# A change to a kernel

A Trainium2 kernel in raw Bass. Each change is traced through the code before it is run; then its result is given, and at the end why.

## The inputs

From the reference program:

~~~python
kernel_name = 'mk_early_fusion_d1_tok_img1024_r4_79979d'
~~~

The reference program's inputs, by name, type and shape:

~~~text
x: float32 [16, 3, 96, 96]
txt: float32 [16, 77, 256]
L0_tok_W: float32 [768, 256]
L0_tok_b: float32 [256]
L0_tok_cls_token: float32 [1, 1, 256]
L0_tok_pos_embedding: float32 [1, 37, 256]
L0_tok_gamma: float32 [256]
L0_tok_beta: float32 [256]
L0_attn_W_dq: float32 [128, 256]
L0_attn_W_uq: float32 [256, 128]
L0_attn_W_dkv: float32 [128, 256]
L0_attn_W_uk: float32 [256, 128]
L0_attn_W_uv: float32 [256, 128]
L0_attn_W_o: float32 [256, 256]
L0_ffn_w_gate: float32 [1024, 256]
L0_ffn_w_up: float32 [1024, 256]
L0_ffn_w_down: float32 [256, 1024]
~~~

## The kernel

This version passes the check below. Parts that the changes do not touch are left out, as marked.

~~~python
from contextlib import ExitStack
import concourse.bass as bass
from concourse import mybir
F32 = mybir.dt.float32
BF16 = mybir.dt.bfloat16
ALU = mybir.AluOpType
ACT = mybir.ActivationFunctionType
AX_X = mybir.AxisListType.X
P = 128
BATCH = 16
PAIRS = BATCH // 2
PATCH = 16
SIDE = 6
NPATCH = SIDE * SIDE
IMG = NPATCH + 1
TXT = 77
T = IMG + TXT
E = 256
EK = E // P
PK = 3 * PATCH * PATCH // P
B_AT = 64
ROWS = B_AT + IMG
HEADS = 16
HS = E // HEADS
LAT = 128
BANKS = 4
HPB = HEADS // BANKS
PARTS = 3
COPIES = 8
SHIFT = P - T
INNER = 1024
IK = INNER // P
HALF = INNER // 2
EPS = 1e-5
TINY = 1e-5
QMAX = 127.0
MAGIC = 1.5 * 2.0 ** 23
NEG = -1e30
def fusion_kernel(nc, patches, txt, tok_w, tok_b, cls, pos, gamma, beta, w_dq, w_uqT, w_dkv, w_uk,
                  w_uv, w_oT, w_gateT, w_upT, w_downT, identity, masks, out):
    with ExitStack() as ctx:
        def sb(name, shape, dt=F32):
            return ctx.enter_context(nc.sbuf_tensor(name, shape, dt))
        def psum(name, shape):
            return ctx.enter_context(nc.psum_tensor(name, shape, F32))
        def sem(name):
            return ctx.enter_context(nc.semaphore(name))
        ident = sb("ident", [P, P])
        ident_h = sb("ident_h", [P, P], BF16)
        picks = sb("picks", [P, BANKS + 1, P], BF16)
        mask_sb = sb("mask_sb", [P, 2, T], BF16)
        maxmask = sb("maxmask", [P, 2, HPB, T], BF16)
        w_emb = sb("w_emb", [P, PK, E])
        tokbias = sb("tokbias", [P, E])
        posrow = sb("posrow", [P, E])
# ... lines 56 to 58 left out
        uqT_sb = sb("uqT_sb", [P, E])
        dkv_sb = sb("dkv_sb", [P, E])
        uk_sb = sb("uk_sb", [P, EK, LAT])
        uv_sb = sb("uv_sb", [P, EK, LAT])
# ... lines 63 to 65 left out
        w_qkv = sb("w_qkv", [P, EK, 3 * E])
        wg_f = sb("wg_f", [P, EK * INNER])
        wu_f = sb("wu_f", [P, EK * INNER])
        wd_f = sb("wd_f", [P, IK * E])
        wg = sb("wg", [P, EK, INNER], BF16)
        wu = sb("wu", [P, EK, INNER], BF16)
        wd = sb("wd", [P, IK, E], BF16)
        ones = sb("ones", [P, P])
        eps_t = sb("eps_t", [P, 2])
        w_abs = sb("w_abs", [P, 4])
        w_mean = sb("w_mean", [P, 4])
        w_inv = sb("w_inv", [P, 4])
        w_fac = sb("w_fac", [P, 4])
        nhalf = sb("nhalf", [P, 2])
        h = sb("h", [P, BATCH, E])
        pat = sb("pat", [P, PK, ROWS])
        emb = sb("emb", [P, E])
        embn = sb("embn", [P, E])
        e_st = sb("e_st", [P, 6])
# ... lines 85 to 94 left out
        rest = sb("rest", [P, 2, 2 * E])
        stT = sb("stT", [P, 2, 2, 8 * T + SHIFT], BF16)
        vone = sb("vone", [P, 2, HEADS, HS + 1])
        nmax = sb("nmax", [P, HEADS])
        nmax_r = sb("nmax_r", [P, HEADS])
        nmax_p = sb("nmax_p", [P, HPB, BANKS, PARTS], BF16)
        prob = sb("prob", [P, BANKS, 4, T])
        rsum = sb("rsum", [P, HEADS])
        y = sb("y", [P, E])
# ... lines 104 to 114 left out
        ga = sb("ga", [P, 2, HALF])
        hid = sb("hid", [P, INNER])
        hq = sb("hq", [P, INNER])
        hqb = sb("hqb", [P, INNER], BF16)
        hT = sb("hT", [P, IK, T], BF16)
        res = sb("res", [P, 2, E])
        S_ps = psum("S_ps", [P, BANKS, 512])
        G_ps = psum("G_ps", [P, 512])
        U_ps = psum("U_ps", [P, 512])
        M0 = psum("M0", [P, 512])
        M1 = psum("M1", [P, 512])
        fT_ps = G_ps[:, :].bitcast(BF16)
        D_ps = U_ps[:, 0:E]
        emb_ps = M0[:, 0:E]
        St_ps = S_ps[:].rearrange("p j n -> p (j n)").bitcast(BF16).rearrange("p (j n) -> p j n", j=BANKS)
        M1_h = M1[:, :].bitcast(BF16)
        Y_ps = M0[:, 0:HEADS * (HS + 1)].rearrange("p (h d) -> p h d", h=HEADS)
        ld_const = sem("ld_const")
        ld_tok = sem("ld_tok")
        ld_row = sem("ld_row")
        ld_attn = sem("ld_attn")
        ld_ffn = sem("ld_ffn")
        ld_txt = sem("ld_txt")
        ld_pat = sem("ld_pat")
        stored = sem("stored")
        set_dve = sem("set_dve")
        set_pool = sem("set_pool")
        zero_rows = sem("zero_rows")
        wq_ps = sem("wq_ps")
        wq_sb = sem("wq_sb")
        keff_ps = sem("keff_ps")
        keff_sb = sem("keff_sb")
        wkv_ps = sem("wkv_ps")
        wkv_sb = sem("wkv_sb")
        wabs = sem("wabs")
        wsum = sem("wsum")
        wscale = sem("wscale")
        wstep = sem("wstep")
        wternary = sem("wternary")
        s_emb_ps = sem("s_emb_ps")
        s_emb = sem("s_emb")
        s_est = sem("s_est")
        s_emv = sem("s_emv")
        s_eve = sem("s_eve")
        s_ers = sem("s_ers")
        s_embn = sem("s_embn")
        s_embg = sem("s_embg")
# ... lines 162 to 201 left out
        s_ga = sem("s_ga")
        s_hid = sem("s_hid")
        s_hs = sem("s_hs")
        s_hq = sem("s_hq")
        s_hqb = sem("s_hqb")
        s_hT_ps = sem("s_hT_ps")
        s_hT = sem("s_hT")
        s_d_ps = sem("s_d_ps")
        s_res = sem("s_res")
        N_CONST, N_TOK, N_ROW, N_ATTN, N_FFN, N_TXT = 80, 16, 96, 96, 48, 48
        ZERO_ROWS = 2
        def hrow(i, x, a=0, b=T):
            return h[a:b, bass.ds(i * 2 + x, 1), :].rearrange("p o e -> p (o e)")
        block = ctx.enter_context(nc.Block())
        @block.sync
        def _(sp):
            sp.dma_start(pat[:], patches[0]).then_inc(ld_pat, 16)
            sp.dma_start(w_emb[:], tok_w.rearrange("(k p) e -> p k e", p=P)).then_inc(ld_tok, 16)
            sp.dma_start(ident[:], identity).then_inc(ld_const, 16)
            sp.dma_start(dq_sb[:], w_dq).then_inc(ld_attn, 16)
            sp.dma_start(uqT_sb[:], w_uqT).then_inc(ld_attn, 16)
            sp.dma_start(dkv_sb[:], w_dkv).then_inc(ld_attn, 16)
            sp.dma_start(uk_sb[:], w_uk.rearrange("(k p) e -> p k e", p=P)).then_inc(ld_attn, 16)
            sp.dma_start(uv_sb[:], w_uv.rearrange("(k p) e -> p k e", p=P)).then_inc(ld_attn, 16)
            sp.dma_start(oT_sb[:], w_oT.rearrange("(k p) e -> p k e", p=P)).then_inc(ld_attn, 16)
            sp.dma_start(wg_f[:].rearrange("p (k e) -> p k e", k=EK),
                         w_gateT.rearrange("(k p) e -> p k e", p=P)).then_inc(ld_ffn, 16)
            sp.dma_start(wu_f[:].rearrange("p (k e) -> p k e", k=EK),
                         w_upT.rearrange("(k p) e -> p k e", p=P)).then_inc(ld_ffn, 16)
            sp.dma_start(wd_f[:].rearrange("p (k e) -> p k e", k=IK),
                         w_downT.rearrange("(k p) e -> p k e", p=P)).then_inc(ld_ffn, 16)
            def load_patches(i):
                sp.wait_ge(s_emb_ps, i)
                sp.dma_start(pat[:], patches[bass.ds(i, 1)].rearrange("o p k r -> (o p) k r"))\
                    .then_inc(ld_pat, 16)
            def store(i):
                sp.wait_ge(s_res, i * 2 + 1)
                sp.dma_start(out[bass.ds(i * 2, 1)].rearrange("o t e -> (o t) e"), res[0:T, 0])\
                    .then_inc(stored, 16)
                sp.wait_ge(s_res, i * 2 + 2)
                o = out[bass.ds(i * 2 + 1, 1)].rearrange("o t e -> (o t) e")
                sp.dma_start(o[IMG:IMG + B_AT], res[0:B_AT, 1]).then_inc(stored, 16)
                sp.dma_start(o[0:IMG], res[B_AT:ROWS, 1]).then_inc(stored, 16)
                sp.dma_start(o[ROWS:T], res[ROWS:T, 1]).then_inc(stored, 16)
            load_patches(1)
            load_patches(2)
            with sp.Fori(1, PAIRS - 2) as i:
                load_patches(i + 2)
                store(i - 1)
            for i in range(PAIRS - 2, PAIRS + 1):
                store(i - 1)
            sp.wait_ge(stored, PAIRS * 64)
        @block.gpsimd
        def _(pool):
            pool.memset(tokbias[:], 0.0).then_inc(zero_rows, 1)
            pool.memset(posrow[:], 0.0).then_inc(zero_rows, 1)
            pool.memset(nhalf[:], -0.5).then_inc(set_pool, 1)
            pool.memset(ones[:], 1.0).then_inc(set_pool, 1)
            pool.memset(stT[:], 0.0).then_inc(set_pool, 1)
            pool.memset(vone[:], 1.0).then_inc(set_pool, 1)
            pool.memset(eps_t[:], EPS).then_inc(set_pool, 1)
            pool.wait_ge(set_pool, 5)
            def embed(i):
                pool.wait_ge(s_emv, i + 1)
                pool.tensor_tensor(e_ve[0:ROWS], e_mv[0:ROWS, 1:2], eps_t[0:ROWS, 0:1], ALU.add).then_inc(s_eve, 1)
                pool.wait_ge(s_eve, i + 1)
                pool.tensor_tensor(e_rs[0:ROWS], e_ve[0:ROWS], nhalf[0:ROWS, 0:1], ALU.pow).then_inc(s_ers, 1)
            def ln1(i):
                pool.wait_ge(s_amv, i * 2 + 2)
                pool.tensor_tensor(a_ve[0:T], a_mv[0:T, :, 1], eps_t[0:T], ALU.add).then_inc(s_ave, 1)
                pool.wait_ge(s_ave, i + 1)
                pool.tensor_tensor(a_rs[0:T], a_ve[0:T], nhalf[0:T], ALU.pow).then_inc(s_ars, 1)
            def part_c(i, x):
                n = i * 2 + x
                pool.wait_ge(s_partb, n * 2 + 2)
                r = rest[0:T, x].rearrange("p (s h o d) -> p s h o d", s=2, h=HEADS, o=1)
                pool.tensor_tensor(stk[0:T, x, 0, :, 6:8], r[:, 0].broadcast_to([T, HEADS, 2, HS]),
                                   stk[0:T, x, 0, :, 3:4].broadcast_to([T, HEADS, 2, HS]),
                                   ALU.subtract).then_inc(s_partc, 1)
                pool.tensor_tensor(stk[0:T, x, 1, :, 2:6:3], r[:, 1].broadcast_to([T, HEADS, 2, HS]),
                                   stk[0:T, x, 1, :, 1:2].broadcast_to([T, HEADS, 2, HS]),
                                   ALU.subtract).then_inc(s_partc, 1)
            def ln2(i, x):
                pool.wait_ge(s_fmv, i * 2 + x + 1)
                pool.tensor_tensor(f_ve[0:T], f_mv[0:T, 1:2], eps_t[0:T, 0:1], ALU.add).then_inc(s_fve, 1)
                pool.wait_ge(s_fve, i * 2 + x + 1)
                pool.tensor_tensor(f_rs[0:T], f_ve[0:T], nhalf[0:T, 0:1], ALU.pow).then_inc(s_frs, 1)
            def iteration(i, last=False):
                part_c(i, 0)
                part_c(i, 1)
                if i is not 0:
                    ln2(i - 1, 1)
                if not last:
                    embed(i + 1)
                    ln1(i + 1)
                ln2(i, 0)
            embed(0)
            ln1(0)
            iteration(0)
            with pool.Fori(1, PAIRS - 1) as i:
                iteration(i)
            iteration(PAIRS - 1, last=True)
            ln2(PAIRS - 1, 1)
        @block.scalar
        def _(act):
            act.dma_start(ident_h[:], masks[:, 0:P]).then_inc(ld_const, 16)
            act.dma_start(picks[:], masks[:, P:P * (BANKS + 2)].rearrange("p (m t) -> p m t", t=P)).then_inc(ld_const, 16)
            m = masks[:, P * (BANKS + 2):].rearrange("p (x m t) -> p x m t", x=2, t=T)
            act.dma_start(mask_sb[:], m[:, :, 0]).then_inc(ld_const, 16)
            act.dma_start(maxmask[:], m[:, :, 1:]).then_inc(ld_const, 16)
            act.wait_ge(zero_rows, ZERO_ROWS)
            for at in (0, B_AT):
                act.dma_start(tokbias[at:at + 1], cls[0]).then_inc(ld_row, 16)
                act.dma_start(tokbias[at + 1:at + IMG],
                              tok_b.rearrange("(o e) -> o e", o=1).broadcast_to([NPATCH, E])).then_inc(ld_row, 16)
                act.dma_start(posrow[at:at + IMG], pos[0]).then_inc(ld_row, 16)
            act.dma_start(gam[:], gamma.rearrange("(o e) -> o e", o=1).broadcast_to([P, E])).then_inc(ld_tok, 16)
            act.dma_start(bet[:], beta.rearrange("(o e) -> o e", o=1).broadcast_to([P, E])).then_inc(ld_tok, 16)
            hp = h[:].rearrange("p (i x) e -> p i x e", x=2)
            tp = txt.rearrange("(i x) t e -> t i x e", x=2)
            act.dma_start(hp[IMG:T, :, 0], tp[:, :, 0]).then_inc(ld_txt, 16)
            act.dma_start(hp[0:B_AT, :, 1], tp[0:B_AT, :, 1]).then_inc(ld_txt, 16)
            act.dma_start(hp[ROWS:T, :, 1], tp[B_AT:TXT, :, 1]).then_inc(ld_txt, 16)
            act.wait_ge(wq_ps, 1)
            act.activation(w_qkv[:, :, 0:E], G_ps[:].rearrange("p (k e) -> p k e", k=EK), ACT.Copy,
                           scale=HS ** -0.5).then_inc(wq_sb, 1)
            act.copy(wqT[:].rearrange("p k e -> p (k e)"), U_ps[:]).then_inc(wq_sb, 1)
            act.wait_ge(keff_ps, 1)
            act.copy(kv_eff[:], G_ps[:]).then_inc(keff_sb, 1)
            act.wait_ge(wkv_ps, 1)
            act.copy(w_qkv[:, 0, E:3 * E], U_ps[:]).then_inc(wkv_sb, 1)
            act.wait_ge(wkv_ps, 2)
            act.copy(w_qkv[:, 1, E:3 * E], G_ps[:]).then_inc(wkv_sb, 1)
            def evac_xnT(i):
                act.wait_ge(s_xnT_ps, i + 1)
                act.copy(xnT[:].rearrange("p k t -> p (k t)"), M0[:, 0:EK * 2 * T]).then_inc(s_xnT, 1)
            def part_a(i, x):
                act.wait_ge(s_qk_ps, i * 2 + x + 1)
                q = M1[0:T].rearrange("p (s h o d) -> p s h o d", s=2, h=HEADS, o=1)
                act.copy(stk[0:T, x, 0, :, 0:3], q[:, 0].broadcast_to([T, HEADS, 3, HS])).then_inc(s_parta, 1)
                act.copy(stk[0:T, x, 1, :, 0:7:3], q[:, 1].broadcast_to([T, HEADS, 3, HS])).then_inc(s_parta, 1)
            def part_b(i, x):
                act.wait_ge(s_rest, i * 2 + x + 1)
                r = rest[0:T, x].rearrange("p (s h o d) -> p s h o d", s=2, h=HEADS, o=1)
                act.copy(stk[0:T, x, 0, :, 3:6], r[:, 0].broadcast_to([T, HEADS, 3, HS])).then_inc(s_partb, 1)
                act.copy(stk[0:T, x, 1, :, 1:8:3], r[:, 1].broadcast_to([T, HEADS, 3, HS])).then_inc(s_partb, 1)
            def evac_stack(i, x):
                for n in range(4):
                    act.wait_ge(s_stk_ps, (i * 2 + x) * 4 + n + 1)
                    act.copy(stT[:, n % 2, n // 2, 0:8 * T], St_ps[:, n, 0:8 * T]).then_inc(s_stk, 1)
            def evac_max(i, x):
                act.wait_ge(s_nmT_ps, i * 2 + x + 1)
                act.copy(maxmask[0:BANKS * PARTS, x].rearrange("p c t -> p (c t)"),
                         M1_h[0:BANKS * PARTS, 0:HPB * T]).then_inc(s_nmT, 1)
            def evac_v(i):
                act.wait_ge(s_v_ps, i + 1)
                act.copy(vone[0:T, :, :, 0:HS],
                         M0[0:T].rearrange("p (x h d) -> p x h d", x=2, h=HEADS)).then_inc(s_v, 1)
            def exp(i, x):
                for n in range(2):
                    act.wait_ge(s_st_ps, (i * 2 + x) * 2 + n + 1)
                    if not (i is 0 and x == 0):
                        act.wait_ge(s_y_ps, i * 2 + x)
                    act.activation(prob[0:T, 2 * n:2 * n + 2].rearrange("p g c t -> p g (c t)"),
                                   S_ps[0:T, 2 * n:2 * n + 2, 0:4 * T], ACT.Exp).then_inc(s_prob, 1)
            def tanh(i, x, n):
                act.wait_ge(s_gu_ps, (i * 2 + x) * 2 + n + 1)
                act.activation(th[0:T, n], G_ps[0:T], ACT.Tanh, scale=xs[0:T, 2:3]).then_inc(s_th, 1)
            def evac_hT(i, x):
                act.wait_ge(s_hT_ps, i * 2 + x + 1)
                act.copy(hT[:].rearrange("p k t -> p (k t)"), fT_ps[:, 0:IK * T]).then_inc(s_hT, 1)
            def quant(i, x):
                act.wait_ge(s_hs, (i * 2 + x) * 5 + 4)
                act.activation(hq[0:T], hid[0:T], ACT.Copy, scale=hs[0:T, 4:5], bias=MAGIC).then_inc(s_hq, 1)
            def iteration(i, last=False):
                ffn = i is not 0
                part_b(i, 0)
                part_a(i, 1)
                if ffn:
                    tanh(i - 1, 0, 0)
                evac_v(i)
                part_b(i, 1)
                evac_stack(i, 0)
                if ffn:
                    tanh(i - 1, 0, 1)
                    quant(i - 1, 0)
                evac_max(i, 0)
                exp(i, 0)
                if ffn:
                    evac_hT(i - 1, 0)
                evac_stack(i, 1)
                if not last:
                    evac_xnT(i + 1)
                if ffn:
                    tanh(i - 1, 1, 0)
                    tanh(i - 1, 1, 1)
                evac_max(i, 1)
                exp(i, 1)
                if ffn:
                    quant(i - 1, 1)
                if not last:
                    part_a(i + 1, 0)
                if ffn:
                    evac_hT(i - 1, 1)
            evac_xnT(0)
            part_a(0, 0)
            iteration(0)
            with act.Fori(1, PAIRS - 1) as i:
                iteration(i)
            iteration(PAIRS - 1, last=True)
# ... lines 412 to 414 left out
                quant(PAIRS - 1, x)
                evac_hT(PAIRS - 1, x)
        @block.vector
        def _(dve):
            dve.wait_ge(ld_row, N_ROW)
            dve.tensor_tensor(tokbias[0:ROWS], tokbias[0:ROWS], posrow[0:ROWS], ALU.add).then_inc(set_dve, 1)
            def embed_stats(i):
                dve.wait_ge(s_emb_ps, i + 1)
                dve.tensor_tensor(emb[0:ROWS], emb_ps[0:ROWS], tokbias[0:ROWS], ALU.add).then_inc(s_emb, 1)
                dve.wait_ge(ld_txt, N_TXT)
                dve.wait_ge(s_emb, i + 1)
                dve.bn_stats(e_st[0:ROWS], emb[0:ROWS]).then_inc(s_est, 1)
                dve.wait_ge(ld_txt, N_TXT)
                dve.wait_ge(s_est, i + 1)
                dve.bn_aggr(e_mv[0:ROWS], e_st[0:ROWS]).then_inc(s_emv, 1)
            def embed_norm(i):
                dve.wait_ge(s_ers, i + 1)
                dve.tensor_scalar(embn[0:ROWS], emb[0:ROWS], e_mv[0:ROWS, 0:1], e_rs[0:ROWS, 0:1],
                                  ALU.subtract, ALU.mult).then_inc(s_embn, 1)
                dve.wait_ge(s_embn, i + 1)
                dve.tensor_tensor(emb[0:ROWS], embn[0:ROWS], gam[0:ROWS], ALU.mult).then_inc(s_embg, 1)
                dve.wait_ge(s_embg, i + 1)
                for x, at in ((0, 0), (1, B_AT)):
                    dve.tensor_tensor(hrow(i, x, at, at + IMG), emb[at:at + IMG], bet[at:at + IMG],
                                      ALU.add).then_inc(s_h[x], 1)
            def ln1_stats(i):
                for x in range(2):
                    dve.wait_ge(ld_txt, N_TXT)
                    dve.wait_ge(s_h[x], i + 1)
                    dve.bn_stats(a_st[0:T, x], hrow(i, x)).then_inc(s_ast[x], 1)
                for x in range(2):
                    dve.wait_ge(ld_txt, N_TXT)
                    dve.wait_ge(s_ast[x], i + 1)
                    dve.bn_aggr(a_mv[0:T, x], a_st[0:T, x]).then_inc(s_amv, 1)
            def ln1_norm(i):
                dve.wait_ge(s_ars, i + 1)
                if i is not 0:
                    dve.wait_ge(s_xnT_ps, i)
                for x in range(2):
                    dve.tensor_scalar(xn[0:T, x], hrow(i, x), a_mv[0:T, x, 0:1], a_rs[0:T, x:x + 1],
                                      ALU.subtract, ALU.mult).then_inc(s_xn, 1)
            def take_rest(i, x):
                n = i * 2 + x
                dve.wait_ge(s_parta, n * 2 + 2)
                dve.tensor_tensor(rest[0:T, x].rearrange("p (s h d) -> p s h d", s=2, h=HEADS),
                                  M1[0:T].rearrange("p (s h d) -> p s h d", s=2, h=HEADS),
                                  stk[0:T, x, :, :, 0], ALU.subtract).then_inc(s_rest, 1)
            def row_max(i, x):
                for j in range(BANKS):
                    dve.wait_ge(s_s_ps, (i * 2 + x) * 4 + j + 1)
                    dve.tensor_reduce(nmax[0:T, j * HPB:(j + 1) * HPB],
                                      S_ps[0:T, j, 0:HPB * T].rearrange("p (c k) -> p c k", c=HPB),
                                      AX_X, ALU.max, negate=True).then_inc(s_nmax, 1)
            def split_max(i, x):
                n = i * 2 + x
                dve.wait_ge(s_nmax, n * 4 + 4)
                whole = nmax[0:T].rearrange("p (j c) -> p j c", j=BANKS)
                left = nmax_r[0:T].rearrange("p (j c) -> p j c", j=BANKS)
                a, b, c = (nmax_p[0:T, :, :, k].rearrange("p c j -> p j c") for k in range(PARTS))
                dve.tensor_copy(a, whole).then_inc(s_nmp, 1)
                dve.wait_ge(s_nmp, n * 4 + 1)
                dve.tensor_tensor(left, whole, a, ALU.subtract).then_inc(s_nmp, 1)
                dve.wait_ge(s_nmp, n * 4 + 2)
                dve.tensor_copy(b, left).then_inc(s_nmp, 1)
                dve.wait_ge(s_nmp, n * 4 + 3)
                dve.tensor_tensor(c, left, b, ALU.subtract).then_inc(s_nmp, 1)
            def attn_out(i, x):
                dve.wait_ge(s_y_ps, i * 2 + x + 1)
                dve.reciprocal(rsum[0:T], Y_ps[0:T, :, HS]).then_inc(s_rsum, 1)
                dve.wait_ge(s_rsum, i * 2 + x + 1)
                dve.tensor_tensor(y[0:T].rearrange("p (h d) -> p h d", h=HEADS), Y_ps[0:T, :, 0:HS],
                                  rsum[0:T].rearrange("p (h o) -> p h o", o=1).broadcast_to([T, HEADS, HS]),
                                  ALU.mult).then_inc(s_y, 1)
                dve.wait_ge(s_y, i * 2 + x + 1)
                dve.tensor_tensor(hrow(i, x), hrow(i, x), y[0:T], ALU.add).then_inc(s_h2, 1)
            def ln2_stats(i, x):
                n = i * 2 + x
                dve.wait_ge(ld_txt, N_TXT)
                dve.wait_ge(s_h2, n + 1)
                dve.bn_stats(f_st[0:T], hrow(i, x)).then_inc(s_fst, 1)
                dve.wait_ge(ld_txt, N_TXT)
                dve.wait_ge(s_fst, n + 1)
                dve.bn_aggr(f_mv[0:T], f_st[0:T]).then_inc(s_fmv, 1)
            def ffn_in(i, x):
                n = i * 2 + x
                dve.wait_ge(s_frs, n + 1)
                dve.tensor_scalar(fx[0:T], hrow(i, x), f_mv[0:T, 0:1], f_rs[0:T, 0:1],
                                  ALU.subtract, ALU.mult).then_inc(s_fx, 1)
                dve.wait_ge(s_fx, n + 1)
                dve.tensor_reduce(xs[0:T, 0:1], fx[0:T], AX_X, ALU.max, apply_absolute_value=True).then_inc(s_xs, 1)
# ... lines 505 to 507 left out
                dve.reciprocal(xs[0:T, 4:5], xs[0:T, 1:2]).then_inc(s_xs, 1)
                dve.tensor_scalar(xs[0:T, 2:3], xs[0:T, 1:2], w_fac[0:T, 0:1], None, ALU.mult).then_inc(s_xs, 1)
                dve.tensor_scalar(xs[0:T, 3:4], xs[0:T, 1:2], xs[0:T, 1:2], w_fac[0:T, 1:2],
                                  ALU.mult, ALU.mult).then_inc(s_xs, 1)
                dve.wait_ge(s_xs, n * 6 + 3)
                dve.tensor_scalar(xs[0:T, 5:6], xs[0:T, 4:5], QMAX, None, ALU.mult).then_inc(s_xs, 1)
                dve.wait_ge(s_xs, n * 6 + 6)
                dve.tensor_scalar(fq[0:T], fx[0:T], xs[0:T, 5:6], MAGIC, ALU.mult, ALU.add).then_inc(s_fq, 1)
                dve.wait_ge(s_fq, n + 1)
                dve.tensor_scalar(fqb[0:T], fq[0:T], MAGIC, None, ALU.subtract).then_inc(s_fqb, 1)
            def evac_fxT(i, x):
                dve.wait_ge(s_fxT_ps, i * 2 + x + 1)
                dve.tensor_copy(fxT[:].rearrange("p k t -> p (k t)"), fT_ps[:, 0:EK * T]).then_inc(s_fxT, 1)
            def gate_up(i, x, n):
                c = (i * 2 + x) * 2 + n
                dve.wait_ge(s_th, c + 1)
                dve.scalar_tensor_tensor(ga[0:T, n], th[0:T, n], 1.0, G_ps[0:T], ALU.add, ALU.mult).then_inc(s_ga, 1)
                dve.wait_ge(s_ga, c + 1)
                dve.tensor_tensor(hid[0:T, n * HALF:(n + 1) * HALF], ga[0:T, n], U_ps[0:T],
                                  ALU.mult).then_inc(s_hid, 1)
            def hidden_scale(i, x):
                n = i * 2 + x
                dve.wait_ge(s_hid, n * 2 + 2)
                dve.tensor_reduce(hs[0:T, 0:1], hid[0:T], AX_X, ALU.max, apply_absolute_value=True).then_inc(s_hs, 1)
                dve.wait_ge(s_hs, n * 5 + 1)
                dve.tensor_scalar(hs[0:T, 1:2], hs[0:T, 0:1], xs[0:T, 3:4], TINY, ALU.mult, ALU.max).then_inc(s_hs, 1)
                dve.wait_ge(s_hs, n * 5 + 2)
                dve.reciprocal(hs[0:T, 2:3], hs[0:T, 1:2]).then_inc(s_hs, 1)
                dve.wait_ge(s_hs, n * 5 + 3)
                dve.tensor_scalar(hs[0:T, 4:5], hs[0:T, 2:3], xs[0:T, 3:4], QMAX, ALU.mult, ALU.mult).then_inc(s_hs, 1)
                dve.tensor_scalar(hs[0:T, 5:6], hs[0:T, 1:2], w_fac[0:T, 2:3], None, ALU.mult).then_inc(s_hs, 1)
            def hidden_int(i, x):
                n = i * 2 + x
                dve.wait_ge(s_hq, n + 1)
                dve.tensor_scalar(hqb[0:T], hq[0:T], MAGIC, None, ALU.subtract).then_inc(s_hqb, 1)
            def ffn_out(i, x):
                n = i * 2 + x
                dve.wait_ge(s_d_ps, n + 1)
                dve.wait_ge(s_hs, n * 5 + 5)
                if i is not 0:
                    dve.wait_ge(stored, i * 64)
                dve.scalar_tensor_tensor(res[0:T, x], D_ps[0:T], hs[0:T, 5:6], hrow(i, x),
                                         ALU.mult, ALU.add).then_inc(s_res, 1)
            dve.wait_ge(set_dve, 1)
            dve.wait_ge(ld_tok, 3 * 16)
            embed_stats(0)
            embed_norm(0)
            dve.wait_ge(ld_txt, N_TXT)
            ln1_stats(0)
            ln1_norm(0)
            take_rest(0, 0)
            def weight_scales():
                dve.wait_ge(ld_ffn, N_FFN)
                for n, w in enumerate((wg_f, wu_f, wd_f)):
                    dve.tensor_reduce(w_abs[:, n:n + 1], w[:], AX_X, ALU.add, apply_absolute_value=True).then_inc(wabs, 1)
                dve.wait_ge(wsum, 1)
                dve.tensor_scalar(w_mean[:, 0:3], U_ps[:, 0:3], 1.0 / (E * INNER), TINY, ALU.mult, ALU.max).then_inc(wscale, 1)
                dve.wait_ge(wscale, 1)
                dve.reciprocal(w_inv[:, 0:3], w_mean[:, 0:3]).then_inc(wscale, 1)
                dve.tensor_scalar(w_fac[:, 0:1], w_mean[:, 0:1], 0.5 / QMAX, None, ALU.mult).then_inc(wscale, 1)
                dve.tensor_scalar(w_fac[:, 1:2], w_mean[:, 0:1], w_mean[:, 1:2], 0.5 / QMAX / QMAX,
                                  ALU.mult, ALU.mult).then_inc(wscale, 1)
                dve.tensor_scalar(w_fac[:, 2:3], w_mean[:, 2:3], 1.0 / QMAX, None, ALU.mult).then_inc(wscale, 1)
            def ternary(n, w, wt):
                flat = wt[:].rearrange("p k e -> p (k e)")
                dve.wait_ge(wscale, 5)
                dve.tensor_scalar(w[:], w[:], w_inv[:, n:n + 1], MAGIC, ALU.mult, ALU.add).then_inc(wstep, 1)
                dve.wait_ge(wstep, 2 * n + 1)
                dve.tensor_scalar(flat, w[:], MAGIC, 1.0, ALU.subtract, ALU.min).then_inc(wstep, 1)
                dve.wait_ge(wstep, 2 * n + 2)
                dve.tensor_scalar(flat, flat, -1.0, None, ALU.max).then_inc(wternary, 1)
            def iteration(i, last=False):
                ffn = i is not 0
                if ffn:
                    evac_fxT(i - 1, 0)
                    attn_out(i - 1, 1)
                    ln2_stats(i - 1, 1)
                take_rest(i, 1)
                if ffn:
                    gate_up(i - 1, 0, 0)
                else:
                    weight_scales()
                row_max(i, 0)
                split_max(i, 0)
                if ffn:
                    gate_up(i - 1, 0, 1)
                    hidden_scale(i - 1, 0)
                    ffn_in(i - 1, 1)
                    hidden_int(i - 1, 0)
                if not last:
                    embed_stats(i + 1)
                if ffn:
                    evac_fxT(i - 1, 1)
                else:
                    ternary(0, wg_f, wg)
                if not last:
                    embed_norm(i + 1)
                    ln1_stats(i + 1)
                if ffn:
                    ffn_out(i - 1, 0)
                else:
                    ternary(1, wu_f, wu)
                if not last:
                    ln1_norm(i + 1)
                if ffn:
                    gate_up(i - 1, 1, 0)
                row_max(i, 1)
                split_max(i, 1)
                if ffn:
                    gate_up(i - 1, 1, 1)
                attn_out(i, 0)
                if ffn:
                    hidden_scale(i - 1, 1)
                ln2_stats(i, 0)
                if ffn:
                    hidden_int(i - 1, 1)
                else:
                    ternary(2, wd_f, wd)
                if not last:
                    take_rest(i + 1, 0)
                ffn_in(i, 0)
                if ffn:
                    ffn_out(i - 1, 1)
            iteration(0)
# ... lines 632 to 650 left out
        def _(pe):
            def transpose_xn(i):
                pe.wait_ge(s_xn, i * 2 + 2)
                pe.wait_ge(s_emb, i + 1)
                for x in range(2):
                    for k in range(EK):
                        mm = pe.transpose(M0[:, (k * 2 + x) * T:(k * 2 + x + 1) * T],
                                          xn[0:T, x, k * P:(k + 1) * P], ident[0:T, 0:T])
                mm.then_inc(s_xnT_ps, 1)
            def project_qk(i, x):
                if x == 0:
                    pe.wait_ge(s_xnT, i + 1)
                    if i is not 0:
                        pe.wait_ge(s_nmT, i * 2)
                else:
                    pe.wait_ge(s_rest, i * 2 + 1)
                for k in range(EK):
                    mm = pe.matmul(M1[0:T], xnT[:, k, x * T:(x + 1) * T], w_qkv[:, k, 0:2 * E],
                                   start=k == 0, stop=k == EK - 1)
                mm.then_inc(s_qk_ps, 1)
            def project_v(i):
                if i is not 0:
                    pe.wait_ge(s_y, i * 2)
                for x in range(2):
                    for k in range(EK):
                        mm = pe.matmul(M0[0:T, x * E:(x + 1) * E], xnT[:, k, x * T:(x + 1) * T],
                                       w_qkv[:, k, 2 * E:3 * E], start=k == 0, stop=k == EK - 1)
                mm.then_inc(s_v_ps, 1)
            def stack(i, x):
                n = i * 2 + x
                pe.wait_ge(s_partc, n * 2 + 2)
                for m in range(4):
                    if m % 2 == 0 and not (i is 0 and x == 0):
                        pe.wait_ge(s_prob, n * 2 - 1 + m // 2)
                    for hd in range(8):
                        mm = pe.transpose(St_ps[:, m, hd * T:(hd + 1) * T],
                                          stk[0:T, x, m % 2, m // 2 * 8 + hd].rearrange("p g d -> p (g d)"),
                                          ident_h[0:T, 0:T])
                    mm.then_inc(s_stk_ps, 1)
            def scores(i, x):
                for j in range(BANKS):
                    if j % 2 == 0:
                        pe.wait_ge(s_stk, (i * 2 + x) * 4 + j + 2)
                    pe.matmul(S_ps[:, j, 0:HPB * T], picks[:, BANKS],
                              mask_sb[:, x:x + 1].broadcast_to([P, HPB, T]), start=True, stop=False)
                    for c in range(HPB):
                        at = (j % 2 * HPB + c) * T
                        mm = pe.matmul(S_ps[:, j, c * T:(c + 1) * T], stT[:, 0, j // 2, at:at + P], stT[:, 1, j // 2, at:at + T],
                                       start=False, stop=c == HPB - 1)
                    mm.then_inc(s_s_ps, 1)
            def scores_T(i, x):
                for j in range(BANKS):
                    pe.wait_ge(s_nmax, (i * 2 + x) * 4 + j + 1)
                    for c in range(HPB):
                        at = (j % 2 * HPB + c) * T
                        pe.matmul(S_ps[:, j, c * T:(c + 1) * T], stT[:, 1, j // 2, at:at + P], stT[:, 0, j // 2, at:at + T],
                                  start=c == 0, stop=False)
            def transpose_max(i, x):
                pe.wait_ge(s_nmp, (i * 2 + x) * 4 + 4)
                for c in range(HPB):
                    mm = pe.transpose(M1_h[0:BANKS * PARTS, c * T:(c + 1) * T],
                                      nmax_p[0:T, c].rearrange("p j k -> p (j k)"), ident_h[0:T, 0:T])
                mm.then_inc(s_nmT_ps, 1)
            def add_max_mask(i, x):
                pe.wait_ge(s_nmT, i * 2 + x + 1)
                for j in range(BANKS):
                    mm = pe.matmul(S_ps[:, j, 0:HPB * T], picks[:, j],
                                   maxmask[:, x].rearrange("p c t -> p (c t)"), start=False, stop=True)
                    if j % 2:
                        mm.then_inc(s_st_ps, 1)
            def values(i, x, last=False):
                pe.wait_ge(s_prob, (i * 2 + x) * 2 + 2)
                pe.wait_ge(s_v, i + 1)
                if not last:
                    pe.wait_ge(s_xnT, i + 2)
                if x == 1:
                    pe.wait_ge(s_y, i * 2 + 1)
                for hd in range(HEADS):
                    mm = pe.matmul(Y_ps[0:T, hd], prob[0:T, hd // HPB, hd % HPB], vone[0:T, x, hd],
                                   start=True, stop=True)
                mm.then_inc(s_y_ps, 1)
            def embed(i, a=0, b=PK):
                if a == 0:
                    pe.wait_ge(ld_pat, (i + 1) * 16)
                    if i is not 0:
                        pe.wait_ge(s_v, i)
                for k in range(a, b):
                    mm = pe.matmul(emb_ps[0:ROWS], pat[:, k], w_emb[:, k], start=k == 0, stop=k == PK - 1)
                if b == PK:
                    mm.then_inc(s_emb_ps, 1)
            def transpose_fx(i, x):
                n = i * 2 + x
                pe.wait_ge(s_fqb, n + 1)
                if not (i is 0 and x == 0):
                    pe.wait_ge(s_hT, n)
                for k in range(EK):
                    mm = pe.transpose(fT_ps[:, k * T:(k + 1) * T], fqb[0:T, k * P:(k + 1) * P], ident_h[0:T, 0:T])
                mm.then_inc(s_fxT_ps, 1)
            def gate_up(i, x, n):
                c = (i * 2 + x) * 2 + n
                if n == 0:
                    pe.wait_ge(s_fxT, i * 2 + x + 1)
                    if not (i is 0 and x == 0):
                        pe.wait_ge(s_res, i * 2 + x)
                else:
                    pe.wait_ge(s_hid, c)
                for ps, w in ((G_ps, wg), (U_ps, wu)):
                    for k in range(EK):
                        mm = pe.matmul(ps[0:T], fxT[:, k], w[:, k, n * HALF:(n + 1) * HALF],
                                       start=k == 0, stop=k == EK - 1)
                mm.then_inc(s_gu_ps, 1)
            def transpose_hid(i, x):
                pe.wait_ge(s_hqb, i * 2 + x + 1)
                for k in range(IK):
                    mm = pe.transpose(fT_ps[:, k * T:(k + 1) * T], hqb[0:T, k * P:(k + 1) * P], ident_h[0:T, 0:T])
                mm.then_inc(s_hT_ps, 1)
            def down(i, x):
                pe.wait_ge(s_hT, i * 2 + x + 1)
                for k in range(IK):
                    mm = pe.matmul(D_ps[0:T], hT[:, k], wd[:, k], start=k == 0, stop=k == IK - 1)
                mm.then_inc(s_d_ps, 1)
            pe.wait_ge(ld_tok, 3 * 16)
            embed(0)
            pe.wait_ge(ld_const, N_CONST)
            pe.wait_ge(ld_attn, N_ATTN)
            for o in range(EK):
                pe.matmul(G_ps[:, o * E:(o + 1) * E], dq_sb[:, o * P:(o + 1) * P], uqT_sb[:], start=True, stop=True)
            for o in range(EK):
                mm = pe.matmul(U_ps[:, o * E:(o + 1) * E], uqT_sb[:, o * P:(o + 1) * P], dq_sb[:], start=True, stop=True)
            mm.then_inc(wq_ps, 1)
            pe.wait_ge(wq_sb, 2)
# ... lines 782 to 786 left out
            pe.wait_ge(keff_sb, 1)
            for k, ps in enumerate((U_ps, G_ps)):
                pe.matmul(ps[:], dkv_sb[:, k * P:(k + 1) * P], kv_eff[:], start=True, stop=True).then_inc(wkv_ps, 1)
            pe.wait_ge(set_pool, 5)
            transpose_xn(0)
            pe.wait_ge(wkv_sb, 2)
            project_qk(0, 0)
            def iteration(i, last=False):
                ffn = i is not 0
                project_qk(i, 1)
                if ffn:
                    gate_up(i - 1, 0, 0)
                project_v(i)
                stack(i, 0)
                if ffn:
                    gate_up(i - 1, 0, 1)
                else:
                    pe.wait_ge(wabs, 3)
                    pe.matmul(U_ps[:, 0:3], ones[:], w_abs[:, 0:3], start=True, stop=True).then_inc(wsum, 1)
                scores(i, 0)
                if not last:
                    embed(i + 1, 0, 2)
                scores_T(i, 0)
                pe.wait_ge(s_rest, i * 2 + 2)
                transpose_max(i, 0)
                if not last:
                    embed(i + 1, 2, 4)
                add_max_mask(i, 0)
                if ffn:
                    transpose_hid(i - 1, 0)
                if not last:
                    embed(i + 1, 4, PK)
                if ffn:
                    down(i - 1, 0)
                    transpose_fx(i - 1, 1)
                stack(i, 1)
                if ffn:
                    gate_up(i - 1, 1, 0)
                if not last:
                    transpose_xn(i + 1)
                scores(i, 1)
                if ffn:
                    gate_up(i - 1, 1, 1)
                values(i, 0, last)
                scores_T(i, 1)
                transpose_max(i, 1)
                add_max_mask(i, 1)
                if not last:
                    project_qk(i + 1, 0)
                if ffn:
                    transpose_hid(i - 1, 1)
                values(i, 1, last)
                if ffn:
                    down(i - 1, 1)
                transpose_fx(i, 0)
# ... lines 842 to 853 left out
def kernel(x, txt, L0_tok_W, L0_tok_b, L0_tok_cls_token, L0_tok_pos_embedding, L0_tok_gamma, L0_tok_beta,
# ... lines 855 to 867 left out
    masks = np.zeros((P, P * (BANKS + 2) + 2 * (1 + HPB) * T), ml_dtypes.bfloat16)
# ... lines 869 to 873 left out
    for n, o in enumerate((order, order_b)):
# ... lines 875 to 877 left out
        masks[SHIFT:P, at + T:at + (1 + HPB) * T] = np.tile(m.T, (1, HPB))
# ... lines 879 to 887 left out
    args = {k: nc.dram_tensor(k, v.shape, mybir.dt.from_np(v.dtype), kind="ExternalInput").ap()
            for k, v in arrays.items()}
    out = nc.dram_tensor("out", (BATCH, T, E), F32, kind="ExternalOutput").ap()
# ... lines 891 to 894 left out
~~~

## The check

Each version is built for the chip and then run in the instruction-level simulator with its race detector on. The run must end, and the outputs must be finite and agree with the reference within bounds. A version can fail by a data race, a semaphore race, a deadlock, NaN or inf, wrong values, a read of memory that it has not written, or a refusal by the build. The simulator fills memory that was never written with NaN and refuses most reads of bytes that still belong to an earlier tile.

## Change 1, to the kernel above

~~~diff
--- before.py
+++ after.py
@@ -72,6 +72,7 @@
         wd = sb("wd", [P, IK, E], BF16)
         ones = sb("ones", [P, P])
         eps_t = sb("eps_t", [P, 2])
+        scratch = sb("scratch", [P, EK * INNER], BF16)
         w_abs = sb("w_abs", [P, 4])
         w_mean = sb("w_mean", [P, 4])
         w_inv = sb("w_inv", [P, 4])
@@ -130,6 +131,7 @@
         M1_h = M1[:, :].bitcast(BF16)
         Y_ps = M0[:, 0:HEADS * (HS + 1)].rearrange("p (h d) -> p h d", h=HEADS)
         ld_const = sem("ld_const")
+        ld_emb = sem("ld_emb")
         ld_tok = sem("ld_tok")
         ld_row = sem("ld_row")
         ld_attn = sem("ld_attn")
@@ -149,6 +151,7 @@
         wabs = sem("wabs")
         wsum = sem("wsum")
         wscale = sem("wscale")
+        wround = sem("wround")
         wstep = sem("wstep")
         wternary = sem("wternary")
         s_emb_ps = sem("s_emb_ps")
@@ -208,7 +211,8 @@
         s_hT = sem("s_hT")
         s_d_ps = sem("s_d_ps")
         s_res = sem("s_res")
-        N_CONST, N_TOK, N_ROW, N_ATTN, N_FFN, N_TXT = 80, 16, 96, 96, 48, 48
+        N_CONST, N_EMB, N_TOK, N_ROW, N_ATTN, N_FFN, N_TXT = 80, 16, 32, 96, 96, 48, 96
+        N_TXT_FIRST = 48
         ZERO_ROWS = 2
         def hrow(i, x, a=0, b=T):
             return h[a:b, bass.ds(i * 2 + x, 1), :].rearrange("p o e -> p (o e)")
@@ -216,14 +220,13 @@
         @block.sync
         def _(sp):
             sp.dma_start(pat[:], patches[0]).then_inc(ld_pat, 16)
-            sp.dma_start(w_emb[:], tok_w.rearrange("(k p) e -> p k e", p=P)).then_inc(ld_tok, 16)
-            sp.dma_start(ident[:], identity).then_inc(ld_const, 16)
+            sp.dma_start(w_emb[:], tok_w.rearrange("(k p) e -> p k e", p=P)).then_inc(ld_emb, 16)
             sp.dma_start(dq_sb[:], w_dq).then_inc(ld_attn, 16)
             sp.dma_start(uqT_sb[:], w_uqT).then_inc(ld_attn, 16)
-            sp.dma_start(dkv_sb[:], w_dkv).then_inc(ld_attn, 16)
             sp.dma_start(uk_sb[:], w_uk.rearrange("(k p) e -> p k e", p=P)).then_inc(ld_attn, 16)
             sp.dma_start(uv_sb[:], w_uv.rearrange("(k p) e -> p k e", p=P)).then_inc(ld_attn, 16)
             sp.dma_start(oT_sb[:], w_oT.rearrange("(k p) e -> p k e", p=P)).then_inc(ld_attn, 16)
+            sp.dma_start(dkv_sb[:], w_dkv).then_inc(ld_attn, 16)
             sp.dma_start(wg_f[:].rearrange("p (k e) -> p k e", k=EK),
                          w_gateT.rearrange("(k p) e -> p k e", p=P)).then_inc(ld_ffn, 16)
             sp.dma_start(wu_f[:].rearrange("p (k e) -> p k e", k=EK),
@@ -257,7 +260,7 @@
             pool.memset(posrow[:], 0.0).then_inc(zero_rows, 1)
             pool.memset(nhalf[:], -0.5).then_inc(set_pool, 1)
             pool.memset(ones[:], 1.0).then_inc(set_pool, 1)
-            pool.memset(stT[:], 0.0).then_inc(set_pool, 1)
+            pool.memset(stT[:, :, :, 8 * T:], 0.0).then_inc(set_pool, 1)
             pool.memset(vone[:], 1.0).then_inc(set_pool, 1)
             pool.memset(eps_t[:], EPS).then_inc(set_pool, 1)
             pool.wait_ge(set_pool, 5)
@@ -304,11 +307,14 @@
             ln2(PAIRS - 1, 1)
         @block.scalar
         def _(act):
+            act.dma_start(ident[:], identity).then_inc(ld_const, 16)
             act.dma_start(ident_h[:], masks[:, 0:P]).then_inc(ld_const, 16)
-            act.dma_start(picks[:], masks[:, P:P * (BANKS + 2)].rearrange("p (m t) -> p m t", t=P)).then_inc(ld_const, 16)
-            m = masks[:, P * (BANKS + 2):].rearrange("p (x m t) -> p x m t", x=2, t=T)
-            act.dma_start(mask_sb[:], m[:, :, 0]).then_inc(ld_const, 16)
-            act.dma_start(maxmask[:], m[:, :, 1:]).then_inc(ld_const, 16)
+            hp = h[:].rearrange("p (i x) e -> p i x e", x=2)
+            tp = txt.rearrange("(i x) t e -> t i x e", x=2)
+            def load_text(a, b):
+                act.dma_start(hp[IMG:T, a:b, 0], tp[:, a:b, 0]).then_inc(ld_txt, 16)
+                act.dma_start(hp[0:B_AT, a:b, 1], tp[0:B_AT, a:b, 1]).then_inc(ld_txt, 16)
+                act.dma_start(hp[ROWS:T, a:b, 1], tp[B_AT:TXT, a:b, 1]).then_inc(ld_txt, 16)
             act.wait_ge(zero_rows, ZERO_ROWS)
             for at in (0, B_AT):
                 act.dma_start(tokbias[at:at + 1], cls[0]).then_inc(ld_row, 16)
@@ -317,11 +323,12 @@
                 act.dma_start(posrow[at:at + IMG], pos[0]).then_inc(ld_row, 16)
             act.dma_start(gam[:], gamma.rearrange("(o e) -> o e", o=1).broadcast_to([P, E])).then_inc(ld_tok, 16)
             act.dma_start(bet[:], beta.rearrange("(o e) -> o e", o=1).broadcast_to([P, E])).then_inc(ld_tok, 16)
-            hp = h[:].rearrange("p (i x) e -> p i x e", x=2)
-            tp = txt.rearrange("(i x) t e -> t i x e", x=2)
-            act.dma_start(hp[IMG:T, :, 0], tp[:, :, 0]).then_inc(ld_txt, 16)
-            act.dma_start(hp[0:B_AT, :, 1], tp[0:B_AT, :, 1]).then_inc(ld_txt, 16)
-            act.dma_start(hp[ROWS:T, :, 1], tp[B_AT:TXT, :, 1]).then_inc(ld_txt, 16)
+            load_text(0, 1)
+            act.dma_start(picks[:], masks[:, P:P * (BANKS + 2)].rearrange("p (m t) -> p m t", t=P)).then_inc(ld_const, 16)
+            m = masks[:, P * (BANKS + 2):].rearrange("p (x m t) -> p x m t", x=2, t=T)
+            act.dma_start(mask_sb[:], m[:, :, 0]).then_inc(ld_const, 16)
+            act.dma_start(maxmask[:], m[:, :, 1:]).then_inc(ld_const, 16)
+            load_text(1, PAIRS)
             act.wait_ge(wq_ps, 1)
             act.activation(w_qkv[:, :, 0:E], G_ps[:].rearrange("p (k e) -> p k e", k=EK), ACT.Copy,
                            scale=HS ** -0.5).then_inc(wq_sb, 1)
@@ -373,6 +380,12 @@
             def quant(i, x):
                 act.wait_ge(s_hs, (i * 2 + x) * 5 + 4)
                 act.activation(hq[0:T], hid[0:T], ACT.Copy, scale=hs[0:T, 4:5], bias=MAGIC).then_inc(s_hq, 1)
+            def sum_abs(n, w):
+                act.wait_ge(ld_ffn, N_FFN)
+                act.activation(scratch[:], w[:], ACT.Abs, accum_out=w_abs[:, n:n + 1]).then_inc(wabs, 1)
+            def round_weights(n, w):
+                act.wait_ge(wscale, 5)
+                act.activation(w[:], w[:], ACT.Copy, scale=w_inv[:, n:n + 1], bias=MAGIC).then_inc(wround, 1)
             def iteration(i, last=False):
                 ffn = i is not 0
                 part_b(i, 0)
@@ -385,20 +398,28 @@
                 if ffn:
                     tanh(i - 1, 0, 1)
                     quant(i - 1, 0)
+                else:
+                    sum_abs(0, wg_f)
                 evac_max(i, 0)
                 exp(i, 0)
                 if ffn:
                     evac_hT(i - 1, 0)
+                else:
+                    round_weights(0, wg_f)
                 evac_stack(i, 1)
                 if not last:
                     evac_xnT(i + 1)
                 if ffn:
                     tanh(i - 1, 1, 0)
                     tanh(i - 1, 1, 1)
+                else:
+                    round_weights(1, wu_f)
                 evac_max(i, 1)
                 exp(i, 1)
                 if ffn:
                     quant(i - 1, 1)
+                else:
+                    round_weights(2, wd_f)
                 if not last:
                     part_a(i + 1, 0)
                 if ffn:
@@ -421,10 +442,10 @@
             def embed_stats(i):
                 dve.wait_ge(s_emb_ps, i + 1)
                 dve.tensor_tensor(emb[0:ROWS], emb_ps[0:ROWS], tokbias[0:ROWS], ALU.add).then_inc(s_emb, 1)
-                dve.wait_ge(ld_txt, N_TXT)
+                dve.wait_ge(ld_row, N_ROW)
                 dve.wait_ge(s_emb, i + 1)
                 dve.bn_stats(e_st[0:ROWS], emb[0:ROWS]).then_inc(s_est, 1)
-                dve.wait_ge(ld_txt, N_TXT)
+                dve.wait_ge(ld_row, N_ROW)
                 dve.wait_ge(s_est, i + 1)
                 dve.bn_aggr(e_mv[0:ROWS], e_st[0:ROWS]).then_inc(s_emv, 1)
             def embed_norm(i):
@@ -438,12 +459,13 @@
                     dve.tensor_tensor(hrow(i, x, at, at + IMG), emb[at:at + IMG], bet[at:at + IMG],
                                       ALU.add).then_inc(s_h[x], 1)
             def ln1_stats(i):
+                n_txt = N_TXT_FIRST if i is 0 else N_TXT
                 for x in range(2):
-                    dve.wait_ge(ld_txt, N_TXT)
+                    dve.wait_ge(ld_txt, n_txt)
                     dve.wait_ge(s_h[x], i + 1)
                     dve.bn_stats(a_st[0:T, x], hrow(i, x)).then_inc(s_ast[x], 1)
                 for x in range(2):
-                    dve.wait_ge(ld_txt, N_TXT)
+                    dve.wait_ge(ld_txt, n_txt)
                     dve.wait_ge(s_ast[x], i + 1)
                     dve.bn_aggr(a_mv[0:T, x], a_st[0:T, x]).then_inc(s_amv, 1)
             def ln1_norm(i):
@@ -549,16 +571,15 @@
                 dve.scalar_tensor_tensor(res[0:T, x], D_ps[0:T], hs[0:T, 5:6], hrow(i, x),
                                          ALU.mult, ALU.add).then_inc(s_res, 1)
             dve.wait_ge(set_dve, 1)
-            dve.wait_ge(ld_tok, 3 * 16)
+            dve.wait_ge(ld_tok, N_TOK)
             embed_stats(0)
             embed_norm(0)
-            dve.wait_ge(ld_txt, N_TXT)
             ln1_stats(0)
             ln1_norm(0)
             take_rest(0, 0)
             def weight_scales():
                 dve.wait_ge(ld_ffn, N_FFN)
-                for n, w in enumerate((wg_f, wu_f, wd_f)):
+                for n, w in ((1, wu_f), (2, wd_f)):
                     dve.tensor_reduce(w_abs[:, n:n + 1], w[:], AX_X, ALU.add, apply_absolute_value=True).then_inc(wabs, 1)
                 dve.wait_ge(wsum, 1)
                 dve.tensor_scalar(w_mean[:, 0:3], U_ps[:, 0:3], 1.0 / (E * INNER), TINY, ALU.mult, ALU.max).then_inc(wscale, 1)
@@ -570,11 +591,9 @@
                 dve.tensor_scalar(w_fac[:, 2:3], w_mean[:, 2:3], 1.0 / QMAX, None, ALU.mult).then_inc(wscale, 1)
             def ternary(n, w, wt):
                 flat = wt[:].rearrange("p k e -> p (k e)")
-                dve.wait_ge(wscale, 5)
-                dve.tensor_scalar(w[:], w[:], w_inv[:, n:n + 1], MAGIC, ALU.mult, ALU.add).then_inc(wstep, 1)
-                dve.wait_ge(wstep, 2 * n + 1)
+                dve.wait_ge(wround, n + 1)
                 dve.tensor_scalar(flat, w[:], MAGIC, 1.0, ALU.subtract, ALU.min).then_inc(wstep, 1)
-                dve.wait_ge(wstep, 2 * n + 2)
+                dve.wait_ge(wstep, n + 1)
                 dve.tensor_scalar(flat, flat, -1.0, None, ALU.max).then_inc(wternary, 1)
             def iteration(i, last=False):
                 ffn = i is not 0
@@ -769,7 +788,7 @@
                 for k in range(IK):
                     mm = pe.matmul(D_ps[0:T], hT[:, k], wd[:, k], start=k == 0, stop=k == IK - 1)
                 mm.then_inc(s_d_ps, 1)
-            pe.wait_ge(ld_tok, 3 * 16)
+            pe.wait_ge(ld_emb, N_EMB)
             embed(0)
             pe.wait_ge(ld_const, N_CONST)
             pe.wait_ge(ld_attn, N_ATTN)
~~~

### Trace

1. The diff, hunk by hunk.
   - `scratch` is added: [P, 2048] BF16, 4096 bytes per partition. New semaphores are `ld_emb` and `wround`.
   - Counts become `N_EMB` 16, `N_TOK` 32, `N_TXT` 96 and `N_TXT_FIRST` 48.
   - SP: `w_emb` signals `ld_emb`; `ident` leaves the queue; `dkv_sb` moves later.
   - Pool: the `stT` memset shrinks to columns `8 * T:`.
   - ACT: `ident` is loaded here, text is loaded by `load_text(0, 1)` and `load_text(1, PAIRS)`, and `picks`, `mask_sb`, `maxmask` move between them.
   - ACT: `sum_abs` and `round_weights` are added and placed in iteration 0.
   - DVE: `embed_stats` waits on `ld_row`; `ln1_stats` waits on 48 or 96; one text wait is removed; `weight_scales` reduces only `wu_f` and `wd_f`; `ternary` waits on `wround`.
   - PE: the first wait is on `ld_emb`.

2. Load counts. `ld_const` gets `ident`, `ident_h`, `picks`, `mask_sb`, `maxmask`: 5 × 16 = 80 = `N_CONST`. `ld_tok` gets `gam` and `bet`: 32. `ld_emb` gets 16. `ld_attn` still gets six DMAs, 96, and only its full total is awaited in printed code. These four waits all stand at full totals.

3. Does the smaller `stT` memset leave a read of unwritten bytes? A row has 8·114 + 14 = 926 columns. `evac_stack` writes 0:912 on all 128 partitions for each of the four (n % 2, n // 2) pairs. The largest read is at = 7·114 = 798 to 926, so it uses the 14 zeroed columns. `scores` for j = 0 waits `s_stk` 2, which covers both halves of group 0; j = 2 waits 4. The tail memset is covered by PE's `pe.wait_ge(set_pool, 5)`. Every column has a writer before its first read.

4. New operands. `sum_abs` reads `wg_f` (fp32, SBUF) and writes bf16 SBUF plus a [P, 1] fp32 accumulator; the Trainium skill's page on ScalarE activation LUTs allows an accumulator output and pointer scales. `round_weights` works elementwise in place on `w` with scale `w_inv[:, n:n + 1]` and an immediate bias, the same shape of call as `quant`. `scratch` is only written. The space total cannot be formed exactly because allocations are left out; growth is 4 KiB, and the printed buffers are nowhere near 208 KiB.

5. Weight scale counts. `wabs` receives 2 from DVE and 1 from ACT; PE waits for 3, the full total, so its order does not matter. `wscale` receives 1 + 4 = 5. `wstep` now rises once per `ternary`, and waits 1, 2, 3 match n + 1. `wround` rises on ACT at n = 0, 1, 2 in order and is awaited as 1, 2, 3. The numbers agree; the placement is still to be run.

6. Can iteration 0 get past `weight_scales`? ACT runs `part_b(0, 0)`, `part_a(0, 1)`, `evac_v(0)`, `part_b(0, 1)`, `evac_stack(0, 0)`, then `sum_abs(0, wg_f)`. DVE runs `take_rest(0, 1)` before `weight_scales`, so `s_rest` reaches 2 and `part_b(0, 1)` can go. PE runs `stack(0, 0)` before `pe.wait_ge(wabs, 3)`, so `evac_stack` can finish. `wabs` reaches 3, `wsum` 1, `wscale` 5. No cycle at this point.

7. Next stretch. DVE does `row_max(0, 0)` and `split_max(0, 0)`. PE goes through `scores_T`, `transpose_max`, `add_max_mask` and `embed(1, 4, PK)`. ACT does `evac_max(0, 0)`, `exp(0, 0)`, then `round_weights(0, wg_f)`: `wround` = 1. DVE's `embed_stats(1)` sees `s_emb_ps` 2, then `ternary(0, ...)` sees `wround` 1 and passes. `embed_norm(1)` and `ln1_stats(1)` follow, the former served by Pool and the latter by the text loads.

8. The following DVE lines in iteration 0 are `ternary(1, wu_f, wu)`, then `if not last: ln1_norm(i + 1)`. `ternary(1, ...)` begins with `dve.wait_ge(wround, n + 1)`, so it needs `wround` ≥ 2. Who supplies the second increment? Only ACT's `round_weights(1, wu_f)`. ACT's order after `round_weights(0, wg_f)` is `evac_stack(0, 1)`, `evac_xnT(1)`, `round_weights(1, wu_f)`.

9. `evac_xnT(1)` waits `s_xnT_ps` ≥ 2. That comes from PE's `transpose_xn(1)`, which starts with `pe.wait_ge(s_xn, i * 2 + 2)`, so it needs `s_xn` ≥ 4. `ln1_norm(0)` gave 2; the other two come only from `ln1_norm(1)`, which sits on DVE behind `ternary(1, ...)`. The ring is: DVE at `wround` 2, ACT at `s_xnT_ps` 2, PE at `s_xn` 4. Each engine's own stream stops at its wait, and all conditions (`i is not 0` false, `last` false) hold in the first `iteration(0)`. Before the change `ternary(1, ...)` waited only on `wscale` and its own engine, so the ring did not exist.

10. Does any other increment break the ring? `wround` has one printed source function, called at three points in ACT's iteration; `s_xn` comes only from `ln1_norm`; `s_xnT_ps` only from `transpose_xn`. The omitted `ffn_in` part belongs to DVE work after this point and cannot help. The hang is independent of timing.

11. Text loads. ACT issues `load_text(0, 1)` and later `load_text(1, PAIRS)` with no wait between, all on `ld_txt`. DVE's `dve.wait_ge(ld_txt, n_txt)` with 48 can be met partly by engine increments of the later DMAs. The Trainium skill's DMA page states that completion is not FIFO per issuing engine and warns of this with two DMAs in flight sharing one semaphore. It is a real fault: six DMAs can contribute to a wait meant for three. It depends on how completions fall.

12. The `embed_stats` wait on `ld_row` 96 is already met by DVE's first wait, and its data come from `emb` under `s_emb`. Image rows and text rows of `h` are disjoint, so `embed_norm(0)` does not need the text. Nothing is lost there.

13. Weighing. The ring of steps 8 and 9 is certain on every schedule and stops the first iteration. The ambiguous wait at 48 is met earlier in the program but is only possible in its effect, and is the main rival (a semaphore race). The forecast is a deadlock among ACT, DVE and PE.

Verdict before the run: it deadlocks (chance of passing: 2 in 100).

### Result

The version failed with a semaphore race.

~~~text
SemaphoreRace: DVE (I-572) waits for semaphore $106 ld_txt >= 48, which can be met by Activation (I-253) (incremented it to 16), Activation (I-254) (incremented it to 32), Activation (I-255) (incremented it to 48) and also by Activation (I-259) (incremented it to 64), Activation (I-260) (incremented it to 80), Activation (I-261) (incremented it to 96): on hardware the wait may pass after either.
~~~

## Trying a fix

Step 11 found this fault: I-572 waits for 48 on `ld_txt`, and I-259 to I-261 of the second `load_text` can fill the count meant for I-253 to I-255. Each batch needs its own semaphore. The ring of steps 8 and 9 needs `round_weights(1, wu_f)` before `evac_xnT(i + 1)`.

~~~diff
--- before.py
+++ after.py
@@ -138,4 +138,5 @@
         ld_ffn = sem("ld_ffn")
         ld_txt = sem("ld_txt")
+        ld_txt_first = sem("ld_txt_first")
         ld_pat = sem("ld_pat")
         stored = sem("stored")
@@ -212,5 +213,5 @@
         s_d_ps = sem("s_d_ps")
         s_res = sem("s_res")
-        N_CONST, N_EMB, N_TOK, N_ROW, N_ATTN, N_FFN, N_TXT = 80, 16, 32, 96, 96, 48, 96
+        N_CONST, N_EMB, N_TOK, N_ROW, N_ATTN, N_FFN, N_TXT = 80, 16, 32, 96, 96, 48, 48
         N_TXT_FIRST = 48
         ZERO_ROWS = 2
@@ -312,8 +313,8 @@
             hp = h[:].rearrange("p (i x) e -> p i x e", x=2)
             tp = txt.rearrange("(i x) t e -> t i x e", x=2)
-            def load_text(a, b):
-                act.dma_start(hp[IMG:T, a:b, 0], tp[:, a:b, 0]).then_inc(ld_txt, 16)
-                act.dma_start(hp[0:B_AT, a:b, 1], tp[0:B_AT, a:b, 1]).then_inc(ld_txt, 16)
-                act.dma_start(hp[ROWS:T, a:b, 1], tp[B_AT:TXT, a:b, 1]).then_inc(ld_txt, 16)
+            def load_text(a, b, done):
+                act.dma_start(hp[IMG:T, a:b, 0], tp[:, a:b, 0]).then_inc(done, 16)
+                act.dma_start(hp[0:B_AT, a:b, 1], tp[0:B_AT, a:b, 1]).then_inc(done, 16)
+                act.dma_start(hp[ROWS:T, a:b, 1], tp[B_AT:TXT, a:b, 1]).then_inc(done, 16)
             act.wait_ge(zero_rows, ZERO_ROWS)
             for at in (0, B_AT):
@@ -324,10 +325,10 @@
             act.dma_start(gam[:], gamma.rearrange("(o e) -> o e", o=1).broadcast_to([P, E])).then_inc(ld_tok, 16)
             act.dma_start(bet[:], beta.rearrange("(o e) -> o e", o=1).broadcast_to([P, E])).then_inc(ld_tok, 16)
-            load_text(0, 1)
+            load_text(0, 1, ld_txt_first)
             act.dma_start(picks[:], masks[:, P:P * (BANKS + 2)].rearrange("p (m t) -> p m t", t=P)).then_inc(ld_const, 16)
             m = masks[:, P * (BANKS + 2):].rearrange("p (x m t) -> p x m t", x=2, t=T)
             act.dma_start(mask_sb[:], m[:, :, 0]).then_inc(ld_const, 16)
             act.dma_start(maxmask[:], m[:, :, 1:]).then_inc(ld_const, 16)
-            load_text(1, PAIRS)
+            load_text(1, PAIRS, ld_txt)
             act.wait_ge(wq_ps, 1)
             act.activation(w_qkv[:, :, 0:E], G_ps[:].rearrange("p (k e) -> p k e", k=EK), ACT.Copy,
@@ -408,4 +409,6 @@
                     round_weights(0, wg_f)
                 evac_stack(i, 1)
+                if not ffn:
+                    round_weights(1, wu_f)
                 if not last:
                     evac_xnT(i + 1)
@@ -413,6 +416,4 @@
                     tanh(i - 1, 1, 0)
                     tanh(i - 1, 1, 1)
-                else:
-                    round_weights(1, wu_f)
                 evac_max(i, 1)
                 exp(i, 1)
@@ -460,11 +461,11 @@
                                       ALU.add).then_inc(s_h[x], 1)
             def ln1_stats(i):
-                n_txt = N_TXT_FIRST if i is 0 else N_TXT
+                loaded, n_txt = (ld_txt_first, N_TXT_FIRST) if i is 0 else (ld_txt, N_TXT)
                 for x in range(2):
-                    dve.wait_ge(ld_txt, n_txt)
+                    dve.wait_ge(loaded, n_txt)
                     dve.wait_ge(s_h[x], i + 1)
                     dve.bn_stats(a_st[0:T, x], hrow(i, x)).then_inc(s_ast[x], 1)
                 for x in range(2):
-                    dve.wait_ge(ld_txt, n_txt)
+                    dve.wait_ge(loaded, n_txt)
                     dve.wait_ge(s_ast[x], i + 1)
                     dve.bn_aggr(a_mv[0:T, x], a_st[0:T, x]).then_inc(s_amv, 1)
~~~

Each text semaphore now receives exactly the 48 that its waits demand, and DVE passes both before `ln2_stats(0, 0)`. `round_weights(1, wu_f)` then needs only `wscale` 5 and earlier ACT work, so `ternary(1, wu_f, wu)` and `ln1_norm(1)` can proceed and the ring is gone. `round_weights(2, wd_f)` follows `exp(0, 1)`, which does not need `ternary(2, wd_f, wd)`. The remaining risks are the new ACT operations' values and waits in left-out lines; they look small. Chance of passing: 86 in 100.

The patched version passed the check.

The pass confirms that splitting the text count removes the reported race; the patched version was not run on a chip. The patch cures the fault and keeps the early start on the first texts. It also moves `round_weights(1, wu_f)` ahead of `evac_xnT(i + 1)`, so that copy gives up its earlier place on ACT. Moving `ternary(1, wu_f, wu)` behind `ln1_norm(i + 1)` on DVE would also break the ring. No run tested the reorder alone.

## Why change 1 failed

The deciding rule is in the Trainium skill's DMA page: completion is not FIFO per issuing engine, and DMAs in flight that share a semaphore can fill each other's count. Before the change the three text DMAs were the whole count, and every text wait stood at that full total. A chip can be harmed too: `bn_stats` could read text rows of `hrow(0, x)` that have not landed. That harm was not run.

The trace in hindsight. Step 13 went wrong in ranking the race of step 11 below the ring because it "is only possible in its effect". The assumption was that the wait must actually be filled wrongly before the run fails. The check lists semaphore races as failures, and the message says "can be met by", so an unordered second group suffices.

The order of the code fits this result: `ln1_stats(0)` stands in DVE's prologue, before `iteration(0)`, while the ring needs `ternary(1, wu_f, wu)` inside that iteration.

The ring of steps 8 and 9 holds on recount. No run shows it, since the race was reported instead. The patched version does not have it: `round_weights(1, wu_f)` now stands before `evac_xnT(i + 1)`, so `wround` can reach 2 without `ln1_norm(1)`.

To carry over. When a change splits a load into DMA groups on one semaphore and adds a wait for a partial total, check whether the later group's increments are ordered after that wait, or after the increments that the wait counts; if they are ordered after neither, it is a semaphore race, and it outranks a deadlock that lies further along the same engine's stream.
